# Rescheduling the one-time weight-preparation sums (base, context and projection column sums) across the first group, with the matching waits and warm-up counts

A Trainium2 kernel in raw Bass, reviewed for correctness before it was run.

## The reference

~~~python
import numpy as np
import jax
import jax.numpy as jnp
def _softmax(x, axis=-1):
    return jax.nn.softmax(x, axis=axis)
def _gelu(x):
    return jax.nn.gelu(x, approximate=True)
def _silu(x):
    return jax.nn.silu(x)
def _sigmoid(x):
    return jax.nn.sigmoid(x)
def _layernorm(x, axis=-1, eps=1e-05):
    m = jnp.mean(x, axis=axis, keepdims=True)
    v = jnp.var(x, axis=axis, keepdims=True)
    return (x - m) / jnp.sqrt(v + eps)
def _scatter_add(tgt, idx, src, axis=0):
    return tgt.at[idx].add(src)
def _segment_sum(src, seg, n):
    return jax.ops.segment_sum(src, seg, n)
kernel_name = 'mk_adaln_ffn_d2_seqx_r8_c5d1bc'
def setup_inputs(seed: int=0):
    np.random.seed(seed)
    _w = jnp.asarray
    def _rec_inputs():
        import jax
        import jax.numpy as jnp
        _rk = jax.random.key(seed)
        x = -0.000125 + 0.9999 * jax.random.normal(jax.random.fold_in(_rk, 1), (64, 32, 512), jnp.float32)
        _lenS = 32 - jax.random.randint(jax.random.fold_in(_rk, 7), (64,), 0, max(1, 32 // 4) + 1, jnp.int32)
        _lenS2 = 32 - jax.random.randint(jax.random.fold_in(_rk, 8), (64,), 0, max(1, 32 // 4) + 1, jnp.int32)
        cond_128 = 0.0061147 + 1.02565 * jax.random.normal(jax.random.fold_in(_rk, 11), (64, 128), jnp.float32)
        fside_S_0 = -0.022604 + 0.987366 * jax.random.normal(jax.random.fold_in(_rk, 12), (32,), jnp.float32)
        return (x, cond_128, fside_S_0)
    x, cond_128, fside_S_0 = _rec_inputs()
    def _L0_cond_setup():
        import jax, jax.numpy as jnp
        import numpy as np
        K = 8
        T = 1.0
        D_EMBD = 128
        IN_C = 32
        OUT_C = 32
        BS = 32
        H = 512
        HID = 128
        key = jax.random.key(seed)
        ks = jax.random.split(key, 10)
        s = lambda fan_in: 1.0 / np.sqrt(fan_in)
        return {'x': jax.random.normal(ks[0], (BS, IN_C, H), dtype=jnp.float32), 'embedding': jax.random.normal(ks[1], (BS, D_EMBD), dtype=jnp.float32), 'W0': jax.random.normal(ks[2], (D_EMBD, HID), dtype=jnp.float32) * s(D_EMBD), 'b0': jnp.zeros((HID,), dtype=jnp.float32), 'W1': jax.random.normal(ks[3], (HID, HID), dtype=jnp.float32) * s(HID), 'b1': jnp.zeros((HID,), dtype=jnp.float32), 'W2': jax.random.normal(ks[4], (HID, K), dtype=jnp.float32) * s(HID), 'b2': jnp.zeros((K,), dtype=jnp.float32), 'weight': jax.random.normal(ks[5], (K, OUT_C, IN_C, 1), dtype=jnp.float32) * s(IN_C), 'bias_k': jax.random.normal(ks[6], (K, OUT_C), dtype=jnp.float32) * 0.1}
    _L0_cond_all = _L0_cond_setup()
    _L0_cond_in = {k: v for k, v in _L0_cond_all.items() if k in ('W0', 'b0', 'W1', 'b1', 'W2', 'b2', 'weight', 'bias_k')}
    del _L0_cond_all
    def _L0_ffn_setup():
        import jax, jax.numpy as jnp
        import numpy as np
        B, S, D_IN, D_OUT = (2, 256, 512, 512)
        E, K, R = (8, 2, 16)
        SCALING = 32.0 / 16.0
        key = jax.random.key(seed)
        ks = jax.random.split(key, 6)
        x = jax.random.normal(ks[0], (B, S, D_IN), dtype=jnp.float32)
        gate_w = jax.random.normal(ks[1], (E, D_IN), dtype=jnp.float32) * 0.02
        base_w = jax.random.normal(ks[2], (D_OUT, D_IN), dtype=jnp.float32) * 0.02
        base_b = jax.random.normal(ks[3], (D_OUT,), dtype=jnp.float32) * 0.02
        lora_A = jax.random.normal(ks[4], (E, R, D_IN), dtype=jnp.float32) * 0.02
        lora_B = jax.random.normal(ks[5], (E, D_OUT, R), dtype=jnp.float32) * 0.02
        return {'x': x, 'gate_w': gate_w, 'base_w': base_w, 'base_b': base_b, 'lora_A': lora_A, 'lora_B': lora_B}
    _L0_ffn_all = _L0_ffn_setup()
    _L0_ffn_in = {k: v for k, v in _L0_ffn_all.items() if k in ('gate_w', 'base_w', 'base_b', 'lora_A', 'lora_B')}
    del _L0_ffn_all
    def _L1_cond_setup():
        import jax, jax.numpy as jnp
        import numpy as np
        from jax import lax
        N, C_IN, L = (32, 32, 512)
        C_OUT, K, GROUPS = (32, 9, 4)
        C_DIM, PAD, STRIDE = (128, 4, 1)
        key = jax.random.key(seed)
        k1, k2, k3, k4, k5 = jax.random.split(key, 5)
        x = jax.random.normal(k1, (N, C_IN, L), dtype=jnp.float32)
        c = jax.random.normal(k2, (N, C_DIM), dtype=jnp.float32)
        weight = jax.random.normal(k3, (C_OUT, C_IN // GROUPS, K), dtype=jnp.float32)
        c_weight = jax.random.normal(k4, (C_OUT, C_DIM), dtype=jnp.float32)
        bias = jax.random.normal(k5, (C_OUT,), dtype=jnp.float32)
        return {'x': x, 'c': c, 'weight': weight, 'c_weight': c_weight, 'bias': bias}
    _L1_cond_all = _L1_cond_setup()
    _L1_cond_in = {k: v for k, v in _L1_cond_all.items() if k in ('weight', 'c_weight')}
    del _L1_cond_all
    def _L1_ffn_setup():
        import jax, jax.numpy as jnp
        import numpy as np
        LORA_SCALE = 16.0 / jnp.sqrt(16.0)
        TOP_K = 2
        key = jax.random.key(seed)
        k1, k2, k3, k4 = jax.random.split(key, 4)
        B_, S, D, O, E, R = (4, 256, 512, 512, 4, 16)
        x = jax.random.normal(k1, (B_, S, D), dtype=jnp.float32)
        router_w = jax.random.normal(k2, (E, D), dtype=jnp.float32) * 0.02
        A = jax.random.normal(k3, (E, R, D), dtype=jnp.float32) * 0.02
        B = jax.random.normal(k4, (O,), dtype=jnp.float32)
        B = jax.random.normal(k4, (E, O, R), dtype=jnp.float32) * 0.02
        return {'x': x, 'router_w': router_w, 'A': A, 'B': B}
    _L1_ffn_all = _L1_ffn_setup()
    _L1_ffn_in = {k: v for k, v in _L1_ffn_all.items() if k in ('router_w', 'A', 'B')}
    del _L1_ffn_all
    return {'x': x, 'cond_128': cond_128, 'fside_S_0': fside_S_0, 'L0_cond_W0': _L0_cond_in['W0'], 'L0_cond_b0': _L0_cond_in['b0'], 'L0_cond_W1': _L0_cond_in['W1'], 'L0_cond_b1': _L0_cond_in['b1'], 'L0_cond_W2': _L0_cond_in['W2'], 'L0_cond_b2': _L0_cond_in['b2'], 'L0_cond_weight': _L0_cond_in['weight'], 'L0_cond_bias_k': _L0_cond_in['bias_k'], 'L0_ffn_gate_w': _L0_ffn_in['gate_w'], 'L0_ffn_base_w': _L0_ffn_in['base_w'], 'L0_ffn_base_b': _L0_ffn_in['base_b'], 'L0_ffn_lora_A': _L0_ffn_in['lora_A'], 'L0_ffn_lora_B': _L0_ffn_in['lora_B'], 'L1_cond_weight': _L1_cond_in['weight'], 'L1_cond_c_weight': _L1_cond_in['c_weight'], 'L1_ffn_router_w': _L1_ffn_in['router_w'], 'L1_ffn_A': _L1_ffn_in['A'], 'L1_ffn_B': _L1_ffn_in['B']}
def reference(x, cond_128, fside_S_0, L0_cond_W0, L0_cond_b0, L0_cond_W1, L0_cond_b1, L0_cond_W2, L0_cond_b2, L0_cond_weight, L0_cond_bias_k, L0_ffn_gate_w, L0_ffn_base_w, L0_ffn_base_b, L0_ffn_lora_A, L0_ffn_lora_B, L1_cond_weight, L1_cond_c_weight, L1_ffn_router_w, L1_ffn_A, L1_ffn_B):
    import jax
    import jax.numpy as jnp
    def _L0_cond_ref(x, embedding, W0, b0, W1, b1, W2, b2, weight, bias_k):
        import jax, jax.numpy as jnp
        import numpy as np
        K = 8
        T = 1.0
        D_EMBD = 128
        IN_C = 32
        OUT_C = 32
        BS = 32
        H = 512
        HID = 128
        h = jax.nn.gelu(embedding @ W0 + b0, approximate=False)
        h = jax.nn.gelu(h @ W1 + b1, approximate=False)
        att = jax.nn.softmax((h @ W2 + b2) / T, axis=-1)
        agg_w = jnp.einsum('bk,koi->boi', att, weight[..., 0])
        agg_b = att @ bias_k
        out = jnp.einsum('boi,bih->boh', agg_w, x) + agg_b[:, :, None]
        return out
    def _L0_ffn_ref(x, gate_w, base_w, base_b, lora_A, lora_B):
        import jax, jax.numpy as jnp
        import numpy as np
        B, S, D_IN, D_OUT = (2, 256, 512, 512)
        E, K, R = (8, 2, 16)
        SCALING = 32.0 / 16.0
        gate_logits = jnp.einsum('bsd,ed->bse', x, gate_w)
        weights, selected = jax.lax.top_k(gate_logits, K)
        weights = jax.nn.softmax(weights.astype(jnp.float32), axis=2).astype(x.dtype)
        result = jnp.einsum('bsd,od->bso', x, base_w) + base_b
        w_full = jnp.sum(jax.nn.one_hot(selected, E, dtype=x.dtype) * weights[..., None], axis=2)
        low = jnp.einsum('bsd,erd->ebsr', x, lora_A)
        lora_out = jnp.einsum('ebsr,eor,bse->bso', low, lora_B, w_full)
        result = result + SCALING * lora_out
        return result
    def _L1_cond_ref(x, c, weight, c_weight, bias):
        import jax, jax.numpy as jnp
        import numpy as np
        from jax import lax
        N, C_IN, L = (32, 32, 512)
        C_OUT, K, GROUPS = (32, 9, 4)
        C_DIM, PAD, STRIDE = (128, 4, 1)
        out = lax.conv_general_dilated(x, weight, window_strides=(STRIDE,), padding=[(PAD, PAD)], dimension_numbers=('NCH', 'OIH', 'NCH'), feature_group_count=GROUPS)
        ctx = jnp.einsum('nd,od->no', c, c_weight)
        out = out + ctx[:, :, None] + bias[None, :, None]
        return out
    def _L1_ffn_ref(x, router_w, A, B):
        import jax, jax.numpy as jnp
        import numpy as np
        LORA_SCALE = 16.0 / jnp.sqrt(16.0)
        TOP_K = 2
        D = x.shape[-1]
        flat = x.reshape(-1, D)
        logits = flat @ router_w.T
        topk_vals, topk_idx = jax.lax.top_k(logits, TOP_K)
        sparse = jnp.full_like(logits, -jnp.inf)
        rows = jnp.arange(logits.shape[0])[:, None]
        sparse = sparse.at[rows, topk_idx].set(topk_vals)
        gates = jax.nn.softmax(sparse, axis=-1)
        mid = jnp.einsum('tf,erf->ter', flat, A)
        all_deltas = jnp.einsum('ter,eor->teo', mid, B) * LORA_SCALE
        delta = jnp.einsum('te,teo->to', gates, all_deltas)
        return delta.reshape(*x.shape[:-1], -1)
    x = x + _L0_ffn_ref(_L0_cond_ref(x, cond_128, L0_cond_W0, L0_cond_b0, L0_cond_W1, L0_cond_b1, L0_cond_W2, L0_cond_b2, L0_cond_weight, L0_cond_bias_k), L0_ffn_gate_w, L0_ffn_base_w, L0_ffn_base_b, L0_ffn_lora_A, L0_ffn_lora_B)
    x = x + _L1_ffn_ref(_L1_cond_ref(x, cond_128, L1_cond_weight, L1_cond_c_weight, fside_S_0), L1_ffn_router_w, L1_ffn_A, L1_ffn_B)
    return x
_drawn_inputs = setup_inputs
def setup_inputs(seed=0):
    import zlib
    import numpy as np
    out = dict(_drawn_inputs(seed))
    spreads = {'L0_cond_b0': (0.0, 0.8), 'L0_cond_b1': (0.0, 0.491), 'L0_cond_b2': (0.0, 0.515)}
    factors = {'L0_cond_bias_k': 2.88,
     'L0_ffn_gate_w': 3.362,
     'L0_ffn_lora_A': 2.993,
     'L0_ffn_lora_B': 2.933}
    for name, (base, spread) in spreads.items():
        noise = np.random.default_rng([zlib.crc32(name.encode()), seed]).standard_normal(out[name].shape)
        drawn = base * np.exp(spread * noise) if base else spread * noise
        out[name] = jnp.asarray(drawn.astype(out[name].dtype))
    for name, factor in factors.items():
        out[name] = (out[name] * factor).astype(out[name].dtype)
    return out
~~~

## The kernel before

This version passed the check below.

Parts that the change does not touch are left out, as marked.

~~~python
from contextlib import ExitStack
import concourse.bass as bass
from concourse import mybir
F32 = mybir.dt.float32
F32R = mybir.dt.float32r
ALU = mybir.AluOpType
ACT = mybir.ActivationFunctionType
AX_X = mybir.AxisListType.X
def two_layer_mixer(nc: bass.Bass, x, cond, fside, W0, b0, W1, b1, W2, b2, mix_w, mix_b,
                    gate_w, base_w, base_b, lora_A, lora_B, conv_w, ctx_w, router_w, A1, B1, out):
    P = 128
    NB, C, D = x.shape
    TT = NB * C // P
    BT = P // C
    TG = 4
    G = TT // TG
    DC = D // P
    CD = cond.shape[1]
    K0 = W2.shape[1]
    E0, R, _ = lora_A.shape
    ER0 = E0 * R
    LG = ER0 + E0
    E1 = router_w.shape[0]
    ER1 = E1 * R
    PJ = ER1 + E1
    CI, TAPS = conv_w.shape[1:]
    PAD = TAPS // 2
    TA = 5
    TB = TAPS - TA
    SCALE0 = 32.0 / 16.0
    SCALE1 = 16.0 / 16.0 ** 0.5
    assert ER0 == P and 2 * ER1 == P and TA * PJ <= 512 and TG * PJ <= 512 and D == 512
    x_h = x.rearrange("(g t b) c d -> g t (b c) d", g=G, b=BT)
    out_h = out.rearrange("(g t b) c d -> g t (b c) d", g=G, b=BT)
    with ExitStack() as ctx:
        def sb(name, shape, dt=F32):
            return ctx.enter_context(nc.sbuf_tensor(name, shape, dt))
        def sem(name):
            return ctx.enter_context(nc.semaphore(name))
# ... lines 40 to 84 left out
        lg_sum = sb("lg_sum", [P, LG])
        base_sum = sb("base_sum", [P, D])
        pj_sum = sb("pj_sum", [P, PJ])
        base_h = sb("base_h", [P, DC, D], F32R)
        base_l = sb("base_l", [P, DC, D], F32R)
# ... lines 90 to 125 left out
        ps = ctx.enter_context(nc.psum_tensor("ps", [P, 8, 512], F32))
        TP0, TP1, ZA, ZB, PR, Y = 0, 1, 2, 3, 4, 5
        MISC = 3
# ... lines 129 to 133 left out
        in_lg, in_base, in_baseb, in_lb, in_conv, in_ctx, in_fside, in_a1, in_b1e = (
            sem(f"in_{n}") for n in ("lg", "base", "baseb", "lb", "conv", "ctx", "fside", "a1", "b1e"))
        x_in = [sem(f"x_in{t}") for t in range(TG)]
        out_done = [sem(f"out_done{t}") for t in range(TG)]
# ... lines 138 to 144 left out
        mixb_mm, mixb_ok, ctx_mm, ctx_ok, mixw_mm, mixw_a, mixw_v = (
            sem(n) for n in ("mixb_mm", "mixb_ok", "ctx_mm", "ctx_ok", "mixw_mm", "mixw_a", "mixw_v"))
        sum_mm, sum_ok, mix_zero, tap_ok, pad_ok = (
            sem(n) for n in ("sum_mm", "sum_ok", "mix_zero", "tap_ok", "pad_ok"))
        inner_ok = sem("inner_ok")
        prep_mm, prep_hi, prep_ok = sem("prep_mm"), sem("prep_hi"), sem("prep_ok")
# ... lines 151 to 162 left out
        def lg_unit(c0):
            moves = []
            for n, c in enumerate((c0, c0 + 1)):
                moves.append((n * LG, la_s[:, c * P:(c + 1) * P]))
                moves.append((n * LG + ER0, gw_s[:, c * P:(c + 1) * P]))
            return dict(need=[(in_lg, 32)], moves=moves, n=2 * LG,
                        full=lgT[:, c0:c0 + 2, :].rearrange("p c e -> p (c e)"))
        def base_unit(c):
            return dict(need=[(in_base, 16)], n=D, hi=base_h[:, c, :], lo=base_l[:, c, :],
                        moves=[(o * P, base_s[:, o, c * P:(c + 1) * P]) for o in range(DC)])
        def ctxw_unit():
            return dict(need=[(in_ctx, 16)], moves=[(0, ctxw_s[:, :])], full=ctxwT[:, :], n=P)
        def lb_unit():
            return dict(need=[(inner_ok, 1)], n=D, hi=lb_h[:, :], lo=lb_l[:, :], spread=DC,
                        moves=[(o * P, lb_s[:, o, :, :].rearrange("p e r -> p (e r)")) for o in range(DC)])
        def pj_unit(c, k0, k1):
            return dict(need=[(in_a1, 32), (pad_ok, 1)], n=(k1 - k0) * PJ,
                        hi=pj_h[:, c, k0:k1, :].rearrange("p k e -> p (k e)"),
                        lo=pj_l[:, c, k0:k1, :].rearrange("p k e -> p (k e)"),
                        moves=[((k - k0) * PJ, a1_s[:, c * P + 2 * PAD - k:c * P + 2 * PAD - k + P])
                               for k in range(k0, k1)])
        def tap_unit(k0, k1):
            return dict(need=[(tap_ok, TAPS)], n=(k1 - k0) * P,
                        hi=tap_h[:, k0:k1, :].rearrange("p k e -> p (k e)"),
                        lo=tap_l[:, k0:k1, :].rearrange("p k e -> p (k e)"),
                        moves=[((k - k0) * P, tapm[:, k, :]) for k in range(k0, k1)])
        def b1e_unit():
            return dict(need=[(inner_ok, 3)], n=D, hi=b1e_h[:, :], lo=b1e_l[:, :], spread=DC,
                        moves=[(o * P, b1e_s[:, o, :, :, :].rearrange("p a e r -> p (a e r)"))
                               for o in range(DC)])
        lg_units = [lg_unit(0), lg_unit(2)]
        for u, bank in zip(lg_units, (TP0, ZA)):
            u["bank"], u["src"] = bank, ps[:, bank, 0:u["n"]]
        units = [base_unit(c) for c in range(DC)] + [ctxw_unit(), lb_unit()]
        units += [pj_unit(c, *k) for c in range(DC) for k in ((0, TA), (TA, TAPS))]
        units += [tap_unit(k, k + 3) for k in range(0, TAPS, 3)] + [b1e_unit()]
        N1 = len(units)
        PREP_BANKS = (TP1, ZA, Y, Y + 1, Y + 2)
        for n, u in enumerate(units):
            u["bank"] = PREP_BANKS[(n - N1 + 2) % len(PREP_BANKS)]
            before = [m for m in range(n) if units[m]["bank"] == u["bank"]]
            u["after"] = before[-1] + 1 if before else 0
            u["his"] = sum("hi" in v for v in units[:n + 1])
            u["src"] = ps[:, u["bank"], 0:u["n"]]
            if "spread" in u:
                u["src"] = u["src"].rearrange("p (o q) -> p q o", o=u["spread"])
                u["hi"], u["lo"] = (v.rearrange("p (q o) -> p q o", o=u["spread"]) for v in (u["hi"], u["lo"]))
        NBASE, NCTX, NPJ = DC, DC + 1, DC + 2 + 2 * DC
        late = list(range(N1))
        late.append("pj_sum")
        late.insert(late.index(NCTX) + 2, "ctx")
        late.insert(late.index(NBASE) + 1, "base_sum")
        shares = [late[len(late) * t // TG:len(late) * (t + 1) // TG] for t in range(TG)]
        def copy_mix_blocks(copy, quads, tiles):
            for q in quads:
                for j in range(BT):
                    src = ps[q * C:(q + 1) * C, PR, :].rearrange("p (m n) -> p m n", n=NB)[:, :, j:NB:BT][:, :, tiles]
                    last = copy(mixT[j * C:(j + 1) * C, tiles, j * C + q:(j + 1) * C:BT], src.rearrange("p m n -> p n m"))
            return last
        def mw_half(where, half, a):
            rows = slice(half * ER1, (half + 1) * ER1)
            if where is ps:
                return ps[rows, TP1, 0:TG // 2 * P].rearrange("p (q n) -> p q n", n=P)
            return mwT[rows, :].rearrange("p (q a n) -> p q a n", a=2, n=P)[:, :, a, :]
        block = ctx.enter_context(nc.Block())
        @block.sync
        def _(sp):
            def load_x(g, t):
                sp.dma_start(xr[:, t, :], x_h[g, t]).then_inc(x_in[t], 16)
            def refill(g):
                for t in range(TG):
                    sp.wait_ge(c0_mm, TG * (g - 1) + t + 1)
                    sp.wait_ge(xb_ok, TG * (g - 1) + t + 1)
                    load_x(g, t)
            def store(g):
                for t in range(TG):
                    sp.wait_ge(out_ok, TG * (g + 1) + t + 1)
                    sp.dma_start(out_h[g, t], outb[:, t, :]).then_inc(out_done[t], 16)
            sp.dma_start(cond_s[:, :], cond).then_inc(in_cond, 16)
            sp.dma_start(w0_s[:, :], W0).then_inc(in_w0, 16)
            sp.dma_start(b0_s[:, :], b0.rearrange("(p a) -> p a", a=1)).then_inc(in_b0, 16)
            sp.dma_start(mixw_s[:, :], mix_w.rearrange("k o i a -> k (o i a)")).then_inc(in_mixw, 16)
            sp.dma_start(w1_s[:, :], W1).then_inc(in_w1, 16)
            sp.dma_start(b1_s[:, :], b1.rearrange("(p a) -> p a", a=1)).then_inc(in_b1, 16)
            sp.dma_start(w2_s[:, :], W2).then_inc(in_w2, 16)
            sp.dma_start(b2_s[:, :], b2.rearrange("(a k) -> a k", a=1)).then_inc(in_b2, 16)
            sp.dma_start(la_s[:, :], lora_A.rearrange("e r d -> (e r) d")).then_inc(in_lg, 16)
            sp.dma_start(gw_s[:, :], gate_w).then_inc(in_lg, 16)
            load_x(0, 0)
            sp.dma_start(mixb_s[:, :, :], mix_b.unsqueeze(1).to_broadcast([K0, BT, C])).then_inc(in_mixb, 16)
            sp.dma_start(base_s[:, :, :], base_w.rearrange("(o p) d -> p o d", p=P)).then_inc(in_base, 16)
            load_x(0, 1)
            sp.dma_start(ctxw_s[:, :], ctx_w.partition_broadcast(BT)).then_inc(in_ctx, 16)
            load_x(0, 2)
            sp.dma_start(lb_in, lora_B.rearrange("e (p o) r -> p e (o r)", p=P)).then_inc(in_lb, 16)
            load_x(0, 3)
            sp.dma_start(a1_s[0:ER1, PAD:PAD + D], A1.rearrange("e r d -> (e r) d")).then_inc(in_a1, 16)
            sp.dma_start(a1_s[ER1:PJ, PAD:PAD + D], router_w).then_inc(in_a1, 16)
            sp.dma_start(conv_s[:, :, :], conv_w.partition_broadcast(BT)).then_inc(in_conv, 16)
            sp.dma_start(fside_s[:, :], fside.rearrange("(p a) -> p a", a=1).partition_broadcast(BT)).then_inc(in_fside, 16)
            sp.dma_start(b1e_in, B1.rearrange("e (p o) r -> p e (o r)", p=P)).then_inc(in_b1e, 16)
            for t in range(TG):
# ... lines 265 to 274 left out
        def _(pool):
# ... lines 276 to 309 left out
            for n in range(2):
                nc.gpsimd.tensor_copy(b1e_s[:, :, n, :, :],
                                      b1e_in.rearrange("p e (o r) -> p o e r", r=R)).then_inc(inner_ok, 1)
            def bias_x(i, t, l1):
                pool.wait_ge(x_in[t], 16 * (i + 1))
                if l1:
                    pool.wait_ge(x1_ok, TG * (i - 1) + t + 1)
                nc.gpsimd.tensor_tensor(xb[:, t, :], xr[:, t, :], baseb_s[:, :], ALU.add).then_inc(xb_step, 1)
# ... lines 318 to 320 left out
            def context(p, after):
                if after:
                    pool.wait_ge(pj_ok, p)
                nc.gpsimd.tensor_tensor(pj_ctx[:, :, :], pj_sum[:, :].unsqueeze(1).to_broadcast([P, TG, PJ]),
                                        ctxbias[:, bass.ds(TG * p, TG)].unsqueeze(2).to_broadcast([P, TG, PJ]),
                                        ALU.mult).then_inc(pj_ctx_ok, 1)
            pool.wait_ge(in_baseb, 16)
            for t in range(TG):
                bias_x(0, t, False)
            pool.wait_ge(sum_ok, 3)
            pool.wait_ge(ctx_ok, 1)
            context(0, False)
# ... lines 333 to 337 left out
        def _(act):
            def prep(n):
                u = units[n]
                if "hi" in u:
                    act.wait_ge(prep_mm, n + 1)
                    nc.scalar.activation(u["hi"], u["src"], ACT.Copy).then_inc(prep_hi, 1)
            act.wait_ge(warm_ok, 1)
            nc.scalar.activation(warm[:, :], warm[:, :], ACT.Gelu)
            act.wait_ge(in_b0, 16)
            act.wait_ge(h1_mm, 1)
            nc.scalar.activation(h1T[:, :], ps[:, MISC, 0:NB], ACT.Gelu, bias=b0_s[:, :]).then_inc(h1_ok, 1)
            act.wait_ge(in_b1, 16)
            act.wait_ge(h2_mm, 1)
            nc.scalar.activation(h2T[:, :], ps[:, MISC, 0:NB], ACT.Gelu, bias=b1_s[:, :]).then_inc(h2_ok, 1)
            act.wait_ge(att_max, 1)
            nc.scalar.activation(att_e[:, :], ps[0:NB, Y, 0:K0], ACT.Exp, bias=att_m[:, :],
                                 accum_out=att_s[:, :]).then_inc(att_exp, 1)
            for n, u in enumerate(lg_units):
                act.wait_ge(lgT_mm, n + 1)
                nc.scalar.activation(u["full"], u["src"], ACT.Copy).then_inc(lg_ok, 1)
            act.wait_ge(mixw_mm, 1)
            act.wait_ge(mix_zero, 1)
            for tiles in (slice(0, TG), slice(TG, TT)):
                copy_mix_blocks(nc.scalar.copy, (0, 1), tiles).then_inc(mixw_a, 1)
            act.wait_ge(sum_mm, 1)
            nc.scalar.activation(lg_sum[:, :], ps[:, MISC, 0:LG], ACT.Copy).then_inc(sum_ok, 1)
            def late_step(n):
                if n == "base_sum":
                    act.wait_ge(sum_mm, 2)
                    nc.scalar.activation(base_sum[:, :], ps[:, MISC, 0:D], ACT.Copy).then_inc(sum_ok, 1)
                elif n == "pj_sum":
                    act.wait_ge(sum_mm, 3)
                    nc.scalar.activation(pj_sum[:, :], ps[:, MISC, 0:PJ], ACT.Copy).then_inc(sum_ok, 1)
                elif n != "ctx":
                    prep(n)
            def bias_term(i, t, first):
                if not first:
                    act.wait_ge(xb_ok, TG * i + t)
                nc.scalar.activation(xb_b[:, :], base_sum[:, :], ACT.Copy,
                                     scale=mixbias[:, bass.ds(TG * i + t, 1)]).then_inc(bias_ok, 1)
            def keep_x1(i, t):
                act.wait_ge(out_ok, TG * (i - 1) + t + 1)
                act.wait_ge(x1_ok, TG * (i - 1) + t + 1)
                nc.scalar.activation(x1p[:, t, :], x1[:, t, :], ACT.Copy).then_inc(x1p_ok, 1)
            def phase1(i, l0, l1, shares=None):
                p = i - 1
                for t in range(TG):
                    if l0:
                        act.wait_ge(c0_mm, TG * i + t + 1)
                        nc.scalar.activation(c0f[:, t, :], ps[:, TP0, :], ACT.Copy).then_inc(c0_full, 1)
                    for n in (shares[t] if shares else ()):
                        late_step(n)
                    if l1:
                        if t + 1 < TG:
                            act.wait_ge(x1T_mm, TG * p + t + 2)
                            nc.scalar.activation(x1Th[:, (t + 1) % 2, :], ps[:, TP1, :], ACT.Copy).then_inc(x1T_hi, 1)
                        act.wait_ge(za_mm, TG * p + t + 1)
                        nc.scalar.activation(zh[:, t, 0:TA, :].rearrange("p k e -> p (k e)"),
                                             ps[:, ZA, 0:TA * PJ], ACT.Copy).then_inc(za_hi, 1)
                        act.wait_ge(zb_mm, TG * p + t + 1)
                        nc.scalar.activation(zh[:, t, TA:TAPS, :].rearrange("p k e -> p (k e)"),
                                             ps[:, ZB, 0:TB * PJ], ACT.Copy).then_inc(zb_hi, 1)
                        keep_x1(i, t)
                        if l0:
                            bias_term(i, t, False)
                    if shares and t:
                        act.wait_ge(mixb_ok, 1)
                        bias_term(0, t - 1, t == 1)
            def phase2(i, l0, l1):
                if l0:
                    act.wait_ge(dif0_ok, i + 1)
                    nc.scalar.activation(gate0["ex"][:, :, :], gate0["dif"][:, :, :], ACT.Exp).then_inc(ex0_ok, 1)
                if not l1:
                    bias_term(0, TG - 1, False)
                if l1:
                    act.wait_ge(dif1_ok, i)
                    nc.scalar.activation(gate1["ex"][:, :, :], gate1["dif"][:, :, :], ACT.Exp).then_inc(ex1_ok, 1)
                if l0:
                    act.wait_ge(lwT_mm, i + 1)
                    nc.scalar.activation(lwTh[:, :], ps[:, TP0, :], ACT.Copy).then_inc(lwT_hi, 1)
                if l1:
                    act.wait_ge(mwT_mm, i)
                    for a in range(2):
                        nc.scalar.activation(mw_half(mwT, 0, a), mw_half(ps, a, a), ACT.Copy).then_inc(mwT_hi, 1)
                if l0:
                    act.wait_ge(x1T_mm, TG * i + 1)
                    nc.scalar.activation(x1Th[:, 0, :], ps[:, TP1, :], ACT.Copy).then_inc(x1T_hi, 1)
            phase1(0, True, False, shares)
            phase2(0, True, False)
            with nc.scalar.Fori(1, G) as i:
                phase1(i, True, True)
                phase2(i, True, True)
            phase1(G, False, True)
            phase2(G, False, True)
        @block.vector
        def _(dve):
            def prep(n):
                u = units[n]
                if "hi" in u:
                    dve.wait_ge(prep_hi, u["his"])
                    nc.vector.tensor_tensor(u["lo"], u["src"], u["hi"].bitcast(F32), ALU.subtract).then_inc(prep_ok, 1)
                else:
                    dve.wait_ge(prep_mm, n + 1)
                    nc.vector.tensor_copy(u["full"], u["src"]).then_inc(prep_ok, 1)
            dve.wait_ge(condT_mm, 1)
            nc.vector.tensor_copy(condT[:, :], ps[:, MISC, 0:NB]).then_inc(condT_ok, 1)
            dve.wait_ge(in_mixw, 16)
            dve.wait_ge(mixw3_zero, 1)
            for n in range(2):
                nc.vector.tensor_copy(mixw3[32 * n:32 * n + K0, :], mixw_s).then_inc(mixw3_hi, 1)
            dve.wait_ge(mixw3_hi, 1)
            nc.vector.tensor_tensor(mixw3[64:64 + K0, :], mixw_s, mixw3[0:K0, :].bitcast(F32),
                                    ALU.subtract).then_inc(mixw3_ok, 1)
            dve.wait_ge(att_mm, 1)
            nc.vector.reduce_max(att_m[:, :], ps[0:NB, Y, 0:K0], AX_X, negate=True).then_inc(att_max, 1)
            dve.wait_ge(att_exp, 1)
            nc.vector.reciprocal(att_r[:, :], att_s[:, :]).then_inc(att_inv, 1)
            dve.wait_ge(att_inv, 1)
            dve.wait_ge(att3_zero, 1)
            nc.vector.tensor_scalar(att3[:, :, 0:K0], att_e[:, :].unsqueeze(1).to_broadcast([NB, 3, K0]),
                                    att_r[:, 0:1], None, ALU.mult).then_inc(att_ok, 1)
            dve.wait_ge(attT_mm, 1)
            nc.vector.tensor_copy(att3T[0:64 + K0, :], ps[0:64 + K0, MISC, 0:NB]).then_inc(att3_hi, 1)
# ... lines 461 to 473 left out
            dve.wait_ge(mixb_ok, 1)
            dve.wait_ge(sum_ok, 1)
            def gates(i, g, logits, e, scale, step_sem, dif_ok, ex_ok, n0, out_w):
                count = [0]
# ... lines 478 to 498 left out
                step(nc.vector.scalar_tensor_tensor(out=g["w"][:, :, :], in0=g["kept"][:, :, :], scalar=scale,
                                                    in1=g["inv"][:, :].unsqueeze(2).to_broadcast([P, TG, e]),
                                                    op0=ALU.mult, op1=ALU.mult))
                assert count[0] == GATE_STEPS
            GATE_STEPS = 7
            def minus_hi(lo, bank, hi):
                return nc.vector.tensor_tensor(lo, bank, hi.bitcast(F32), ALU.subtract)
            def late_step(n):
                if n == "ctx":
                    dve.wait_ge(ctx_mm, 1)
                    dve.wait_ge(in_fside, 16)
# ... lines 510 to 513 left out
                    last.then_inc(ctx_ok, 1)
                elif n not in ("base_sum", "pj_sum"):
                    prep(n)
            def phase1(i, l0, l1, shares=None):
                p = i - 1
                for t in range(TG):
                    if l0:
# ... lines 521 to 523 left out
                        minus_hi(c0l[:, t, :], c0f[:, t, :], c0h[:, t, :]).then_inc(c0_lo, 1)
                    for n in (shares[t] if shares else ()):
                        late_step(n)
                    if l1:
                        if t + 1 < TG:
                            dve.wait_ge(x1T_hi, TG * p + t + 2)
# ... lines 530 to 536 left out
                    if l0:
                        dve.wait_ge(lg_mm, TG * i + t + 1)
                        nc.vector.scalar_tensor_tensor(out=lgs[:, t, :], in0=lg_sum[:, :],
                                                       scalar=mixbias[:, bass.ds(TG * i + t, 1)],
                                                       in1=ps[:, PR, 0:LG], op0=ALU.mult, op1=ALU.add).then_inc(lg_out, 1)
            def phase2(i, l0, l1):
                p = i - 1
                if l0:
# ... lines 545 to 547 left out
                    nc.vector.tensor_tensor(lw[:, :, :].rearrange("p t (e r) -> p t e r", r=R),
                                            lgs[:, :, 0:ER0].rearrange("p t (e r) -> p t e r", r=R),
                                            gate0["w"][:, :, :].unsqueeze(3).to_broadcast([P, TG, E0, R]),
                                            ALU.mult).then_inc(lw_ok, 1)
                if l1:
                    dve.wait_ge(pj_mm, i)
                    dve.wait_ge(pj_ctx_ok, i)
                    nc.vector.tensor_tensor(pj[:, :, :], ps[:, PR, 0:TG * PJ].rearrange("p (t e) -> p t e", e=PJ),
                                            pj_ctx[:, :, :], ALU.add).then_inc(pj_ok, 1)
                    dve.wait_ge(pj_ok, i)
                    gates(i, gate1, pj[:, :, ER1:PJ], E1, SCALE1, gate1_step, dif1_ok, ex1_ok,
                          GATE_STEPS * p, None)
                    nc.vector.tensor_tensor(mw[:, :, :].rearrange("p t (e r) -> p t e r", r=R),
                                            pj[:, :, 0:ER1].rearrange("p t (e r) -> p t e r", r=R),
                                            gate1["w"][:, :, :].unsqueeze(3).to_broadcast([P, TG, E1, R]),
                                            ALU.mult).then_inc(mw_ok, 1)
                if l0:
                    dve.wait_ge(lwT_hi, i + 1)
                    minus_hi(lwTl[:, :], ps[:, TP0, :], lwTh[:, :]).then_inc(lwT_lo, 1)
                def make_x1(t):
                    dve.wait_ge(y_mm, TG * i + t + 1)
                    dve.wait_ge(xb_ok, TG * i + t + 1)
                    if l1:
                        dve.wait_ge(x1p_ok, TG * p + t + 1)
                    nc.vector.tensor_tensor(x1[:, t, :], ps[:, y_bank[t], :], xb[:, t, :], ALU.add).then_inc(x1_ok, 1)
                def make_out(t):
                    dve.wait_ge(d_mm, TG * p + t + 1)
                    dve.wait_ge(x1p_ok, TG * p + t + 1)
                    dve.wait_ge(out_done[t], 16 * i)
                    nc.vector.tensor_tensor(outb[:, t, :], ps[:, ZA + t % 2, :], x1p[:, t, :], ALU.add).then_inc(out_ok, 1)
                if l0:
                    for t in range(TG - 1):
                        make_x1(t)
                if l1:
                    for a in range(2):
                        dve.wait_ge(mwT_hi, 2 * p + a + 1)
                        minus_hi(mw_half(mwT, 1, a), mw_half(ps, a, a), mw_half(mwT, 0, a)).then_inc(mwT_lo, 1)
                    make_out(0)
                    make_out(1)
                if l0:
                    dve.wait_ge(x1T_hi, TG * i + 1)
                    minus_hi(x1Tl[:, 0, :], ps[:, TP1, :], x1Th[:, 0, :]).then_inc(x1T_lo, 1)
                if l0:
                    make_x1(TG - 1)
                if l1:
                    make_out(2)
                    make_out(3)
            dve.sem_inc(out_ok, TG)
            phase1(0, True, False, shares)
            phase2(0, True, False)
            with nc.vector.Fori(1, G) as i:
                phase1(i, True, True)
                phase2(i, True, True)
            phase1(G, False, True)
            phase2(G, False, True)
        @block.tensor
        def _(pe):
            KB = (7,2,4,4,9,2,1)
            def prep(n):
                u = units[n]
                for s, v in u["need"]:
                    pe.wait_ge(s, v)
                if u["after"]:
                    pe.wait_ge(prep_ok, u["after"])
                elif u["bank"] == Y + 1:
                    pe.wait_ge(mixb_ok, 1)
                transposes(u).then_inc(prep_mm, 1)
            def transposes(u):
                for col, src in u["moves"]:
                    rows, cols = src.shape
                    last = nc.tensor.transpose(ps[0:cols, u["bank"], col:col + rows], src, ident[0:rows, 0:rows])
                return last
            def keep_busy(n):
                for _ in range(n):
                    nc.tensor.matmul(ps[:, Y + 2, 0:2 * P], ones_r[:, :], ones_r[:, :].unsqueeze(1).to_broadcast([P, 2, P]), start=True, stop=True)
            pe.wait_ge(consts, 3)
            keep_busy(KB[0])
            pe.wait_ge(in_cond, 16)
            nc.tensor.transpose(ps[:, MISC, 0:NB], cond_s[:, :], ident[0:NB, 0:NB]).then_inc(condT_mm, 1)
            keep_busy(KB[1])
            pe.wait_ge(in_w0, 16)
            pe.wait_ge(condT_ok, 1)
            nc.tensor.matmul(ps[:, MISC, 0:NB], w0_s[:, :], condT[:, :], start=True, stop=True).then_inc(h1_mm, 1)
            keep_busy(KB[2])
            pe.wait_ge(in_w1, 16)
            pe.wait_ge(h1_ok, 1)
            nc.tensor.matmul(ps[:, MISC, 0:NB], w1_s[:, :], h1T[:, :], start=True, stop=True).then_inc(h2_mm, 1)
            keep_busy(KB[3])
            pe.wait_ge(consts, 2)
            pe.wait_ge(in_b2, 16)
            nc.tensor.matmul(ps[0:NB, Y, 0:K0], ones[0:1, 0:NB], b2_s[:, :], start=True, stop=False)
            pe.wait_ge(in_w2, 16)
            pe.wait_ge(h2_ok, 1)
            nc.tensor.matmul(ps[0:NB, Y, 0:K0], h2T[:, :], w2_s[:, :], start=False, stop=True).then_inc(att_mm, 1)
            keep_busy(KB[4])
            pe.wait_ge(att_ok, 1)
            nc.tensor.transpose(ps[0:96, MISC, 0:NB], att3[:, :, :].rearrange("b n k -> b (n k)"),
                                ident[0:NB, 0:NB]).then_inc(attT_mm, 1)
            pe.wait_ge(in_lg, 32)
            for u in lg_units:
                transposes(u).then_inc(lgT_mm, 1)
            keep_busy(KB[5])
            pe.wait_ge(mixw3_ok, 1)
            pe.wait_ge(mixw3_hi, 2)
            pe.wait_ge(att3_ok, 1)
            for m in range(C * C // P):
                last = nc.tensor.matmul(ps[:, PR, m * NB:(m + 1) * NB], mixw3[0:64 + K0, m * P:(m + 1) * P],
                                        att3T[0:64 + K0, :], start=True, stop=True)
            last.then_inc(mixw_mm, 1)
            keep_busy(KB[6])
            pe.wait_ge(in_mixb, 16)
            pe.wait_ge(attT_ok, 1)
# ... lines 660 to 667 left out
            def hi_lo(dst, stationary, moving, start=True, stop=True):
                n = len(stationary)
                for c in range(n):
# ... lines 671 to 673 left out
                    last = nc.tensor.matmul(dst, sh, ml, start=False, stop=end and sl is None)
                    if sl is not None:
                        last = nc.tensor.matmul(dst, sl, mh, start=False, stop=end)
                return last
# ... lines 678 to 696 left out
            def experts1(t):
                cols = slice(t * P, (t + 1) * P)
                nc.tensor.matmul(ps[:, ZA + t % 2, :], mwT[:, cols], b1e_h[:, :], start=True, stop=False)
                nc.tensor.matmul(ps[:, ZA + t % 2, :], mwT[:, cols], b1e_l[:, :], start=False,
                                 stop=True).then_inc(d_mm, 1)
            def late_step(n):
                if n == "base_sum":
                    pe.wait_ge(consts, 3)
                    pe.wait_ge(prep_ok, NBASE)
                    pe.wait_ge(sum_ok, 1)
                    hi_lo(ps[:, MISC, 0:D], [(ones_r[:, :], None)] * DC,
                          [(base_h[:, c, :], base_l[:, c, :]) for c in range(DC)]).then_inc(sum_mm, 1)
                elif n == "ctx":
                    pe.wait_ge(prep_ok, NCTX)
                    pe.wait_ge(sum_ok, 2)
                    nc.tensor.matmul(ps[:, MISC, 0:NB], ctxwT[:, :], condT[:, :], start=True, stop=True).then_inc(ctx_mm, 1)
                elif n == "pj_sum":
                    pe.wait_ge(prep_ok, NPJ)
                    pe.wait_ge(ctx_ok, 1)
                    hi_lo(ps[:, MISC, 0:PJ], [(ones_r[:, :], None)] * DC,
                          [(pj_h[:, c, PAD, :], pj_l[:, c, PAD, :]) for c in range(DC)]).then_inc(sum_mm, 1)
                else:
                    prep(n)
            def phase1(i, l0, l1, shares=None):
                p = i - 1
                for t in range(TG):
                    if l0:
                        pe.wait_ge(x_in[t], 16 * (i + 1))
                        if t:
                            pe.wait_ge(c0_full, TG * i + t)
                        for c in range(DC):
                            last = nc.tensor.matmul(ps[:, TP0, c * P:(c + 1) * P], xr[:, t, c * P:(c + 1) * P],
                                                    mixT[:, bass.ds(TG * i + t, 1), :].rearrange("p a o -> p (a o)"),
                                                    start=True, stop=True)
                        last.then_inc(c0_mm, 1)
                    for n in (shares[t] if shares else ()):
                        late_step(n)
                    if l1:
                        pe.wait_ge(x1T_lo, TG * p + t + 1)
                        if t + 1 < TG:
                            transpose_x1(t + 1)
                        if t:
                            pe.wait_ge(za_lo, TG * p + t)
                        else:
                            pe.wait_ge(out_ok, TG * p + 3)
                        project_x1(t, ZA, 0, TA).then_inc(za_mm, 1)
                        if t:
                            pe.wait_ge(zb_lo, TG * p + t)
                        else:
                            pe.wait_ge(out_ok, TG * p + 4)
                        project_x1(t, ZB, TA, TAPS).then_inc(zb_mm, 1)
                    if l0:
                        pe.wait_ge(c0_full, TG * i + t + 1)
                        if t:
                            pe.wait_ge(lg_out, TG * i + t)
                        elif shares:
                            pe.wait_ge(mixw_a, 2)
                            pe.wait_ge(mixw_v, 2)
                        for c in range(DC):
                            last = nc.tensor.matmul(ps[:, PR, 0:LG], c0f[:, t, c * P:(c + 1) * P], lgT[:, c, :],
                                                    start=c == 0, stop=c == DC - 1)
                        last.then_inc(lg_mm, 1)
            def phase2(i, l0, l1):
                p = i - 1
                if l0:
                    pe.wait_ge(c0_lo, TG * i + 1)
                    base(0)
                if l1:
                    pe.wait_ge(zb_lo, TG * i)
                    if l0:
                        pe.wait_ge(lg_out, TG * (i + 1))
                    hi_lo(ps[:, PR, 0:TG * PJ], [(tap_h[:, k, :], tap_l[:, k, :]) for k in range(TAPS)],
                          [(zh[:, :, k, :], zl[:, :, k, :]) for k in range(TAPS)]).then_inc(pj_mm, 1)
                if l0:
                    pe.wait_ge(c0_lo, TG * i + 2)
                    base(1)
                    pe.wait_ge(lw_ok, i + 1)
                    for t in range(TG):
                        last = nc.tensor.transpose(ps[:, TP0, t * P:(t + 1) * P], lw[:, t, :], ident[:, :])
                    last.then_inc(lwT_mm, 1)
                    pe.wait_ge(c0_lo, TG * i + 3)
                    base(2)
                    pe.wait_ge(lwT_lo, i + 1)
                    for t in range(TG - 1):
                        experts0(t)
                if l1:
                    pe.wait_ge(mw_ok, i)
                    for q in range(TG // 2):
                        last = nc.tensor.transpose(ps[:, TP1, q * P:(q + 1) * P],
                                                   mw[:, 2 * q:2 * q + 2, :].rearrange("p a e -> p (a e)"), ident[:, :])
                    last.then_inc(mwT_mm, 1)
                if l0:
                    pe.wait_ge(c0_lo, TG * i + 4)
                    pe.wait_ge(x1_ok, TG * i + 1)
                    base(3)
                if l1:
                    for t in range(2):
                        pe.wait_ge(mwT_lo, 2 * p + t + 1)
                        experts1(t)
                if l0:
                    transpose_x1(0)
                    experts0(3)
                if l1:
                    for t in (2, 3):
                        pe.wait_ge(out_ok, TG * i + t - 1)
                        experts1(t)
            phase1(0, True, False, shares)
            pe.wait_ge(prep_ok, N1 - 2)
            phase2(0, True, False)
            pe.wait_ge(prep_ok, N1)
            with nc.tensor.Fori(1, G) as i:
                phase1(i, True, True)
                phase2(i, True, True)
            phase1(G, False, True)
            phase2(G, False, True)
_INS = ["x", "cond_128", "fside_S_0", "L0_cond_W0", "L0_cond_b0", "L0_cond_W1", "L0_cond_b1", "L0_cond_W2",
        "L0_cond_b2", "L0_cond_weight", "L0_cond_bias_k", "L0_ffn_gate_w", "L0_ffn_base_w", "L0_ffn_base_b",
        "L0_ffn_lora_A", "L0_ffn_lora_B", "L1_cond_weight", "L1_cond_c_weight", "L1_ffn_router_w",
        "L1_ffn_A", "L1_ffn_B"]
_OUTS = [((64, 32, 512), "float32")]
def kernel(**inputs):
    import numpy as _np
    import concourse.bacc as _bacc
    from concourse import mybir as _mybir
    from concourse.bass_utils import run_bass_kernel_spmd as _run
    nc = _bacc.Bacc("TRN2", target_bir_lowering=False, num_devices=1)
    arrays, args = {}, []
    for name in _INS:
        a = _np.ascontiguousarray(inputs[name])
        arrays[f"in_{name}_dram"] = a
        args.append(nc.dram_tensor(f"in_{name}_dram", a.shape, _mybir.dt.from_np(a.dtype), kind="ExternalInput").ap())
    for i, (shape, dtype) in enumerate(_OUTS):
        dt = _mybir.dt.from_np(_np.dtype(dtype))
        args.append(nc.dram_tensor(f"out_{i}_dram", shape, dt, kind="ExternalOutput").ap())
    two_layer_mixer(nc, *args)
    r = _run(nc, [arrays], core_ids=[0])
    return r.results[0]["out_0_dram"]
~~~

## The change

The change shortens the first group's critical path by moving the one-time column sums to places where the tensor engine would otherwise wait. `base_sum` and `ctx` move later among the weight-preparation units. `pj_sum` leaves phase 1 and runs in the first phase 2, behind `base(1)`, while the gate is being computed. Explicit waits on `sum_ok` replace the orderings that the old positions gave, and the filler matmul counts in `KB` are retuned.

~~~diff
--- before.py
+++ after.py
@@ -208,12 +208,12 @@
                 u["src"] = u["src"].rearrange("p (o q) -> p q o", o=u["spread"])
                 u["hi"], u["lo"] = (v.rearrange("p (q o) -> p q o", o=u["spread"]) for v in (u["hi"], u["lo"]))
         NBASE, NCTX, NPJ = DC, DC + 1, DC + 2 + 2 * DC
         late = list(range(N1))
-        late.append("pj_sum")
-        late.insert(late.index(NCTX) + 2, "ctx")
-        late.insert(late.index(NBASE) + 1, "base_sum")
+        late.insert(late.index(NCTX) + 5, "ctx")
+        late.insert(late.index(NBASE) + 4, "base_sum")
         shares = [late[len(late) * t // TG:len(late) * (t + 1) // TG] for t in range(TG)]
+        assert "base_sum" in shares[1]
         def copy_mix_blocks(copy, quads, tiles):
             for q in quads:
                 for j in range(BT):
                     src = ps[q * C:(q + 1) * C, PR, :].rearrange("p (m n) -> p m n", n=NB)[:, :, j:NB:BT][:, :, tiles]
@@ -401,15 +401,17 @@
                         if l0:
                             bias_term(i, t, False)
                     if shares and t:
                         act.wait_ge(mixb_ok, 1)
+                        act.wait_ge(sum_ok, 2)
                         bias_term(0, t - 1, t == 1)
             def phase2(i, l0, l1):
                 if l0:
                     act.wait_ge(dif0_ok, i + 1)
                     nc.scalar.activation(gate0["ex"][:, :, :], gate0["dif"][:, :, :], ACT.Exp).then_inc(ex0_ok, 1)
                 if not l1:
                     bias_term(0, TG - 1, False)
+                    late_step("pj_sum")
                 if l1:
                     act.wait_ge(dif1_ok, i)
                     nc.scalar.activation(gate1["ex"][:, :, :], gate1["dif"][:, :, :], ACT.Exp).then_inc(ex1_ok, 1)
                 if l0:
@@ -601,9 +603,9 @@
             phase1(G, False, True)
             phase2(G, False, True)
         @block.tensor
         def _(pe):
-            KB = (7,2,4,4,9,2,1)
+            KB = (7,2,4,4,8,3,2)
             def prep(n):
                 u = units[n]
                 for s, v in u["need"]:
                     pe.wait_ge(s, v)
@@ -769,8 +771,10 @@
                           [(zh[:, :, k, :], zl[:, :, k, :]) for k in range(TAPS)]).then_inc(pj_mm, 1)
                 if l0:
                     pe.wait_ge(c0_lo, TG * i + 2)
                     base(1)
+                    if not l1:
+                        late_step("pj_sum")
                     pe.wait_ge(lw_ok, i + 1)
                     for t in range(TG):
                         last = nc.tensor.transpose(ps[:, TP0, t * P:(t + 1) * P], lw[:, t, :], ident[:, :])
                     last.then_inc(lwT_mm, 1)
@@ -803,8 +807,9 @@
             phase1(0, True, False, shares)
             pe.wait_ge(prep_ok, N1 - 2)
             phase2(0, True, False)
             pe.wait_ge(prep_ok, N1)
+            pe.wait_ge(sum_ok, 3)
             with nc.tensor.Fori(1, G) as i:
                 phase1(i, True, True)
                 phase2(i, True, True)
             phase1(G, False, True)
~~~

## The check

The check is the build for the chip, then a run in the instruction-level simulator with its race detector on. The run must end, and the outputs must be finite and agree with the reference within bounds. The ways it can end:

A. it passes
B. a data race: two accesses to the same memory (SBUF, PSUM or DRAM) that nothing orders, a PSUM bank conflict among them
C. a semaphore race: a wait that different increments can meet, or an increment or clear that is not ordered with a wait and can change what the wait sees
D. deadlock or hang: instructions wait on each other for ever, whether the build finds the cycle, the simulator stops, or the run times out
E. NaN or inf turns up in an output or on the way
F. wrong values: finite, but they differ from the reference by more than the check allows
G. a read of memory that was never written or still holds another tile's data, or an access out of bounds
H. the build refuses the kernel: no space, an operand or instruction that the hardware rules do not allow, or a check of the builder such as low-precision accumulation
I. the chip stops the program with an error

## The review, before the run

**The new schedule, in numbers.** There are 18 units: base 0-3, ctxw 4, lb 5, pj 6-13, tap 14-16 and b1e 17. So `NBASE`=4, `NCTX`=5 and `NPJ`=14. Inserting "ctx" at index 10 and then "base_sum" at index 8 gives 20 entries.
- The shares are [0-4], [5,6,7,base_sum,8], [9,ctx,10,11,12] and [13-17].
- `assert "base_sum" in shares[1]` holds.
- Tensor, scalar and vector engines walk the same list, so their order agrees.

**`base_sum` in SBUF (least trusted place).** The scalar engine writes it and reads it again in `bias_term`. Formerly `ctx` sat between units 6 and 7 on the tensor engine. Its wait `sum_ok >= 2` therefore reached the scalar engine through `prep_mm` for unit 7, before the first `bias_term`. Now only unit 8 follows `base_sum` in that share, and unit 8 waits for nothing of the kind. The added `act.wait_ge(sum_ok, 2)` closes this. At t=1 the write has already been issued in shares[1], so the wait cannot block for ever. The last `bias_term` in phase 2 comes after those waits.

**PSUM bank 3 (`MISC` = `ZB`).**
- Preparation uses banks 1, 2, 5, 6 and 7 only, so no unit touches bank 3.
- The base sum waits `sum_ok` 1, meaning `lg_sum` has been read. The context matmul waits `sum_ok` 2. The pj sum waits `ctx_ok` 1, after the vector engine's read.
- No `l1` work runs in `phase2(0, True, False)`, so nothing else writes bank 3 there.
- The next writer is `project_x1(0, ZB, ...)` in the loop. Its wait `out_ok >= 4` is met by the initial `sem_inc(out_ok, TG)` and orders nothing. The new `pe.wait_ge(sum_ok, 3)` before the loop orders it. The scalar engine's `pj_sum` copy also precedes its `lwTh` copy, which the tensor engine waits for through `lwT_lo`.

**Open accumulation groups.** `pj_sum` runs while banks Y and Y+1 hold groups left open by `base`. Its first matmul clears written-bits in bank 3 only, so those groups keep their sums.

**Deadlock in the first phase 2.**
- Tensor: `base(0)`, `base(1)`, then `pj_sum`, which needs `prep_ok` 14 and `ctx_ok` 1. `prep_ok` 16 was already waited for, and `ctx` finished in the third share.
- Scalar: the exponential, `bias_term(0, 3)`, the `pj_sum` copy (`sum_mm` 3), then `lwT_mm`. The tensor engine issues the pj sum before waiting `lw_ok`, so there is no cycle.
- Pool: `bias_x(0, 3)` needs the fourth bias term, which the scalar engine issues before the pj copy. Only then does Pool wait `sum_ok` 3.

**Deadlock in phase 1.** `base_sum` needs only four prepared units, all in share 0. Units 5-7 now come before it. They need loads and Pool work, and no visible Pool step before `inner_ok` waits on the sums. Unit 8 reuses bank Y and waits `prep_ok` 4. Unit 9 reuses Y+1 and waits 5.

**Semaphore counts.** `sum_mm` and `sum_ok` each reach 3 once, from one engine each and in order: lg, base, pj. Each wait value has one meaning. `pj_sum` is emitted only under `not l1`, which is the first call alone, and once on each of the two engines.

**Operands of the sums.** `pj_h` and `pj_l` at tap `PAD`=4 belong to the first-half units 6, 8, 10 and 12, all within `prep_ok` 14. `ctxwT` is unit 4, within 5.

**Readers of `pj_sum` and `ctxbias`.** Pool waits `sum_ok` 3 and `ctx_ok` 1 before `context(0, False)`. The vector engine uses the product only in trip 1, after `pj_ctx_ok`.

**`KB`.** The counts change only filler matmuls into bank 7. Unit 0 writes that bank later on the same engine, and nothing reads the filler.

**Numerics and build.** Shapes, dtypes and arithmetic are unchanged. `late_step` is defined before its new callers.

Left-out lines (Pool setup, `base`, `project_x1`) are untouched. The remaining doubt is an ordering there that relied on the old position of a sum.

A 93%, B 3%, C 0.5%, D 1.5%, E 0.3%, F 0.7%, G 0.5%, H 0.4%, I 0.1%

Forecast: A

## The result

The version passed the check.

## An earlier try

An earlier version of this change failed with a data race:

~~~text
RaceCondition: Single-core race (core 0)
READ(base_sum) without proper synchronization with prior op WRITE(base_sum) which is Activation instruction #33, but this READ is only synchronized with Activation instructions through #28.
Prior Instruction I-366 : ACT Activation wait:S[sum_mm]>=2 out=[dt.float32@base_sum_set:[[512, 128], [1, 512]]] in=[dt.float32@ps_set+1536:[[4096, 128], [1, 512]], 0, 1, 0] func=ActivationFunctionType.Copy  update:S[sum_ok]++1
Current Instruction I-370 : ACT Activation wait:S[mixb_ok]>=1 out=[dt.float32@xb_b_set:[[512, 128], [1, 512]]] in=[dt.float32@base_sum_set:[[512, 128], [1, 512]], 0, dt.float32@mixbias_set:[[16, 128], [1, 1]], 0] func=ActivationFunctionType.Copy  update:S[bias_ok]++1
~~~

From that version to this one:

~~~diff
--- before.py
+++ after.py
@@ -396,18 +396,19 @@
                                              ps[:, ZA, 0:TA * PJ], ACT.Copy).then_inc(za_hi, 1)
                         act.wait_ge(zb_mm, TG * p + t + 1)
                         nc.scalar.activation(zh[:, t, TA:TAPS, :].rearrange("p k e -> p (k e)"),
                                              ps[:, ZB, 0:TB * PJ], ACT.Copy).then_inc(zb_hi, 1)
                         keep_x1(i, t)
                         if l0:
                             bias_term(i, t, False)
                     if shares and t:
                         act.wait_ge(mixb_ok, 1)
+                        act.wait_ge(sum_ok, 2)
                         bias_term(0, t - 1, t == 1)
             def phase2(i, l0, l1):
                 if l0:
                     act.wait_ge(dif0_ok, i + 1)
                     nc.scalar.activation(gate0["ex"][:, :, :], gate0["dif"][:, :, :], ACT.Exp).then_inc(ex0_ok, 1)
                 if not l1:
                     bias_term(0, TG - 1, False)
                     late_step("pj_sum")
                 if l1:
~~~

## Which parts matter

Each of these was run through the same check:

- the change without its part at lines 212 to 216 (from `late.append("pj_sum")`) of the kernel before: failed with a data race ("PsumBankConflict: PSUM bank conflict (core 0): PE WRITE(ps) and the earlier Activation READ(ps) both use PSUM bank 3, partitions 0-31, and nothing orders them: the earlier instruction is Activation instruction #48 and engine PE is only synchronized with Activation instructions through #45. Two engines may not access one 2048-byte PSUM bank within the same 32-partition quadrant at the same time, reads included and whether or not their bytes overlap (here partitions 0-127 on Activation and 0-127 on PE): the bank is one single-ported RAM per partition and t")
- the change without its part at lines 405 to 405 (from `bias_term(0, t - 1, t == 1)`) of the kernel before: failed with a data race ("RaceCondition: Single-core race (core 0) / READ(base_sum) without proper synchronization with prior op WRITE(base_sum) which is Activation instruction #33, but this READ is only synchronized with Activation instructions through #28. / Prior Instruction I-366 : ACT Activation wait:S[sum_mm]>=2 out=[dt.float32@base_sum_set:[[512, 128], [1, 512]]] in=[dt.float32@ps_set+1536:[[4096, 128], [1, 512]], 0, 1, 0] func=ActivationFunctionType.Copy  update:S[sum_ok]++1")
- the change without its part at lines 807 to 807 (from `with nc.tensor.Fori(1, G) as i:`) of the kernel before: passed the check

## Why

**`base_sum`, written and read by the scalar engine.** This is the riskiest place, and the runs decide it. `late_step("base_sum")` copies bank 3 into `base_sum` on the scalar engine, and `bias_term` on the same engine reads it as its input. Program order on one engine does not count as an ordering here. The earlier try, without `act.wait_ge(sum_ok, 2)`, failed on this pair. The run that removed only that line from the final version failed with the same message.

The kernel before had no such wait and passed, because the old list ordered the pair through a wait on another engine. There "ctx" stood between units 6 and 7.
- On the tensor engine, "ctx" waits `pe.wait_ge(sum_ok, 2)`, and unit 7's transposes follow it.
- The scalar engine waits `prep_mm` 8 before its copy of unit 7, so it learned there that `base_sum` had been written.
- Unit 7 was the last entry of the second share, and the first `bias_term` comes straight after that share.

In the new list the second share is [5, 6, 7, base_sum, 8]. On the tensor engine no wait on `sum_ok` 2 falls before unit 8, so the scalar engine's `prep_mm` wait carries nothing about the write.

The added wait cannot block for ever. The second increment of `sum_ok` comes from the scalar engine's own copy, which sits earlier in code order, in the share of t = 1. An entry in the third share would be different. At t = 1 the scalar engine would wait for a copy that it issues only at t = 2. `assert "base_sum" in shares[1]` refuses such a list (not run).

**Bank 3 between the sums.** The three sums and the context matmul all write `ps[:, MISC, ...]`, which is bank 3. Each after the first waits until the previous one has been read. The base sum waits `sum_ok` 1, the context matmul `sum_ok` 2, and the pj sum `ctx_ok` 1.

This chain assumes each sum is issued once. Without the list part, `late.append("pj_sum")` is back while the calls in phase 2 stay, so the code issues the pj sum twice. The second waits only `prep_ok` 14 and `ctx_ok` 1, and neither speaks of the scalar engine's copy of the first. The reported conflict, a tensor-engine write against an earlier scalar-engine read of bank 3, fits that pair. The message gives the read as Activation instruction #48. Counted from the code, by the numbering in which the earlier try's `base_sum` copy is #33, that is the first `pj_sum` copy, and #45 is unit 15's copy, which the tensor engine knows of through `prep_ok` 16. That run tests the double issue, not the new insertion offsets by themselves.

**Bank 3 after the pj sum.** The next writer is `project_x1(0, ZB, ...)` in the loop. The change adds `pe.wait_ge(sum_ok, 3)` before the loop, but the run without it passed. An older chain already orders the two:
- the scalar engine copies `pj_sum` before `lwTh`;
- the vector engine waits `lwT_hi` before it raises `lwT_lo`;
- the tensor engine waits `lwT_lo` in the first phase 2.

The wait makes that order explicit and is not what the pass depends on.

**No cycle in the first phase 2.** On the scalar engine the `pj_sum` copy, which needs `sum_mm` 3, stands before the `lwTh` copy. On the tensor engine the pj sum stands after `base(1)` and before the wait on `lw_ok`. Placed after `pe.wait_ge(lwT_lo, i + 1)`, it would close a cycle: the tensor engine would wait for `lwTh`, and the scalar engine, held at the earlier copy, would wait for the pj sum (not run).

**Not settled.** No run isolates the `KB` counts, the insertion offsets or the place of the pj sum in phase 2. Nothing printed shows whether the new schedule is faster.

## On a chip

The pass says nothing about whether the moved sums and the new `KB` counts save time on a chip; on that nothing is shown. The orderings on bank 3 should matter there too: the Trainium skill's "PSUM — Partial Sum Buffer" reports that overlapping accesses by two engines to one bank and quadrant raise an error, and that colliding reads mostly return wrong data.

## The review in hindsight

The review was right, and the deciding step was the paragraph on `base_sum`. It asked how the scalar engine formerly learned of its own write: "Its wait `sum_ok >= 2` therefore reached the scalar engine through `prep_mm` for unit 7, before the first `bias_term`." It then saw that "only unit 8 follows `base_sum` in that share", and named `act.wait_ge(sum_ok, 2)` as the closing line. The earlier try and the run without that line both fail on this pair.

It also noted that the `pj_sum` copy precedes the `lwTh` copy, "which the tensor engine waits for through `lwT_lo`". The run without `pe.wait_ge(sum_ok, 3)` passed, which agrees with that second ordering. Its count that `pj_sum` is emitted "once on each of the two engines" is the property that the run with the old list broke. No real flaw shows.

## What to carry to other kernels

When work is moved in a schedule, find what its old position ordered for its neighbours; a wait by another engine may have carried an ordering that no line states. Off the tensor engine, a write and a later read of the same buffer on one engine need a wait or an explicit drain between them; program order does not count as an ordering. When a step moves to a new call site, check that it has left the old one, because waits counted for one issue do not protect a second. A wait whose removal still passes may repeat an older chain, so trace that chain before relying on either.
